# A change to a kernel

A Trainium2 kernel in raw Bass. Each change is traced through the code before it is run; then its result is given, and at the end why.

## The inputs

The reference program's inputs, by name, type and shape:

~~~text
x: float32 [1, 2048, 256]
ctx_1024: float32 [1, 1601, 256]
mask_Bx1xS2_bf1: bool [1, 1, 1601]
L0_attn_Wq: float32 [256, 256]
L0_attn_bq: float32 [256]
L0_attn_Wk: float32 [256, 256]
L0_attn_bk: float32 [256]
L0_attn_Wv: float32 [256, 256]
L0_attn_bv: float32 [256]
L0_attn_Wo: float32 [256, 256]
L0_attn_bo: float32 [256]
L0_attn_gamma: float32 [256]
L0_attn_beta: float32 [256]
L0_attn_W1: float32 [256, 1024]
L0_attn_b1: float32 [1024]
L0_attn_W2: float32 [1024, 256]
L0_attn_b2: float32 [256]
L0_xattn_Wq: float32 [256, 256]
L0_xattn_bq: float32 [256]
L0_xattn_Wk: float32 [256, 256]
L0_xattn_bk: float32 [256]
L0_xattn_Wv: float32 [256, 256]
L0_xattn_bv: float32 [256]
L0_xattn_Wo: float32 [256, 256]
L0_xattn_bo: float32 [256]
L0_ffn_wi: float32 [1024, 256]
L0_ffn_bi: float32 [1024]
L0_ffn_wo: float32 [256, 1024]
L0_ffn_bo: float32 [256]
L0_ffn_lora_A: float32 [8, 16, 256]
L0_ffn_lora_B: float32 [8, 1024, 16]
L0_ffn_gate_w: float32 [8, 256]
L0_ffn_gate_b: float32 [8]
L1_attn_qkv_w: float32 [768, 256]
L1_attn_qkv_b: float32 [768]
L1_attn_fc_w: float32 [256, 256]
L1_attn_fc_b: float32 [256]
L1_xattn_Wq: float32 [256, 256]
L1_xattn_bq: float32 [256]
L1_xattn_Wk: float32 [256, 256]
L1_xattn_bk: float32 [256]
L1_xattn_Wv: float32 [256, 256]
L1_xattn_bv: float32 [256]
L1_xattn_Wo: float32 [256, 256]
L1_xattn_bo: float32 [256]
L1_ffn_gate_w: float32 [256, 8]
L1_ffn_gate_b: float32 [8]
L1_ffn_w1: float32 [8, 256, 1024]
L1_ffn_b1: float32 [8, 1024]
L1_ffn_w2: float32 [8, 1024, 256]
L1_ffn_b2: float32 [8, 256]
~~~

## The kernel

This version passes the check below. Parts that the changes do not touch are left out, as marked.

~~~python
import concourse.bass as bass
from concourse import mybir
from contextlib import ExitStack
from functools import partial
F32 = mybir.dt.float32
BF16 = mybir.dt.bfloat16
U8 = mybir.dt.uint8
U32 = mybir.dt.uint32
I32 = mybir.dt.int32
ALU = mybir.AluOpType
ACT = mybir.ActivationFunctionType
AX = mybir.AxisListType
P = 128
S = 2048
D = 256
DT = D // P
# ... lines 17 to 20 left out
SH = 16
COLUMNS = 32
NSH = D // SH
GH = 4
NG = NSH // GH
QC = 512
NQ = S // QC
QT = QC // P
DFF = 1024
FT = DFF // P
E = 8
# ... lines 32 to 39 left out
BAND = 64
BAND_PARTS = ((0, P, 0), (P, 3 * P, 0), (3 * P, QC, P))
class Attention:
    def __init__(self, kind, keys, head_dim):
        self.kind, self.keys, self.head_dim = kind, keys, head_dim
        self.tiles = keys // P + (1 if kind == "band" else 0)
        self.halves = head_dim // SH
        self.heads = GH // self.halves
        self.units = self.heads // 2
        self.pairs = [len(self.key_tiles(c)) for c in range(NQ)]
        self.pairs_group = sum(self.pairs)
        self.jobs = [self.heads * QT * len(self.max_chunks(QT * c)) for c in range(NQ)]
        self.jobs_group = sum(self.jobs)
    def key_tiles(self, c):
        if self.kind == "band":
            return list(range(QT // 2))
        if self.kind == "causal":
            return list(range(min(self.tiles, QT * (c + 1))))
        return list(range(self.tiles))
    def first_query(self, c, kt):
        return max(kt - QT * c, 0) * P if self.kind == "causal" else 0
    def key_start(self, i):
        if self.kind == "band":
            return min(max(i * P - BAND, 0), self.keys - P)
        return i * P
    def max_chunks(self, t):
        if self.kind == "band":
            lo, hi = max(t * P - BAND, 0), min((t + 1) * P + BAND, S)
            return [(lo, hi - lo)]
        end = min(self.keys, (t + 1) * P) if self.kind == "causal" else self.keys
        return [(k, min(QC, end - k)) for k in range(0, end, QC)]
# ... lines 71 to 134 left out
def prepare(nc, t, c, x_tok, x_fm, masks, q_st, k_st, v_grp, load_weights):
    with ExitStack() as ctx:
        user = ctx.enter_context(nc.sbuf_tensor("user_mask", [1, CTX], U8))
        rows = ctx.enter_context(nc.sbuf_tensor("mask_rows", [1, 3, S], BF16))
        ones = ctx.enter_context(nc.sbuf_tensor("ones_bf", [P, P], BF16))
        done, s_x, s_user, s_rows, s_store, s_ones, s_ones_set, s_zeros = (
            ctx.enter_context(nc.semaphore(n)) for n in ("const_done", "load_x", "load_mask", "mask_rows",
# ... lines 142 to 205 left out
class RowNorm:
    def __init__(self, nc, name, sb, pb, sem, x_tok, x_fm, cst, gain=None):
# ... lines 208 to 212 left out
        self.ps = [pb(f"rn_ps{i}", [P, QC], F32) for i in range(2)] if x_fm is not None else None
# ... lines 214 to 220 left out
    def root(self, act, quad):
        q = slice(quad * 4, quad * 4 + 4)
# ... lines 223 to 225 left out
    def scale(self, dve, quad):
        q = slice(quad * 4, quad * 4 + 4)
# ... lines 228 to 252 left out
def load_stacks(sp, at, g, slot, q_st, k_st, parts_q, parts_k, s_load):
    for n, (qp, kp) in enumerate(zip(Q_PARTS, K_PARTS)):
        rows = slice(n, ROWS_SPLIT, len(Q_PARTS))
        for st, parts, part, length in ((q_st, parts_q, qp, S), (k_st, parts_k, kp, at.keys)):
            src = parts[part, bass.ds(g * GH * SH, GH * SH), 0:length]
# ... lines 258 to 260 left out
class GroupAhead:
    def __init__(self, nc, at, name, maxima, stacks, parts, s_load, mask, cst):
        self.at, self.maxima, self.stacks, self.parts, self.s_load, self.mask = at, maxima, stacks, parts, s_load, mask
# ... lines 264 to 276 left out
    def load(self, sp, part):
        if part == 0:
# ... lines 279 to 290 left out
class StepAhead:
# ... lines 292 to 302 left out
    def load(self, sp, part):
        self.maxima.load(sp, part)
# ... lines 305 to 312 left out
def project(nc, at, name, x_fm, kv_fm, kv_source, weights, value_rows, parts_q, parts_k, ahead, cst,
            clear_values=None):
    units = [(side, m, k, min(QC, n - k)) for m in range(DT) for side, n in ((0, S), (1, at.keys))
             for k in range(0, n, QC)]
    first = len(units) // DT
# ... lines 318 to 324 left out
    with ExitStack() as ctx:
        def sb(n, shape, dt):
            return ctx.enter_context(nc.sbuf_tensor(f"{name}_{n}", shape, dt))
# ... lines 328 to 335 left out
        ps_m = [ctx.enter_context(nc.psum_tensor(f"{name}_psm{i}", [P, QC], F32)) for i in range(2)]
        ps_v = ps_m + [ctx.enter_context(nc.psum_tensor(f"{name}_psv{i}", [P, QC], F32)) for i in range(2)]
# ... lines 338 to 344 left out
        def _(sp):
# ... lines 346 to 348 left out
            for u, (side, m, k, n) in enumerate(units):
# ... lines 350 to 355 left out
                dst = (parts_q, parts_k)[side]
# ... lines 357 to 364 left out
            for x in ahead.turn_at:
                if x >= entries_after(len(units) - 1).stop:
                    ahead.send(sp, x, s_read)
            for i in range(NS):
                sp.wait_ge(s_store[i], 16 * len(range(i, len(units), NS)))
            ahead.finish(sp)
        @block.tensor
        def _(pe):
            def entries(some):
                for x in some:
# ... lines 375 to 378 left out
                    ahead.product(pe, x, ps_m[x % 2], s_product)
# ... lines 380 to 389 left out
            for u, (side, m, k, n) in enumerate(units):
# ... lines 391 to 398 left out
                src = (x_fm, kv_fm)[side]
                if u >= NB:
                    pe.wait_ge(s_high, u - NB + 1)
                for t in range(DT):
                    mm = pe.matmul(ps[u % NB][:, 0:n], w_sb[:, side, t, m * P:(m + 1) * P], src[:, t, k:k + n],
# ... lines 404 to 406 left out
            entries(range(entries_after(len(units) - 1).stop, ahead.count))
        @block.scalar
        def _(act):
            act.wait_ge(weights.s_q, 32 * weights.loads)
            for u, (side, m, k, n) in enumerate(units):
# ... lines 412 to 414 left out
                act.activation(exact[:, u % 2, 0:n], ps[u % NB][:, 0:n], ACT.Identity,
                               bias=bias_sb[:, side, m:m + 1]).then_inc(s_exact, 1)
                if u >= NS:
                    act.wait_ge(s_store[u % NS], 16 * (u // NS))
                act.activation(parts[:, u % NS, 0, 0:n], ps[u % NB][:, 0:n], ACT.Identity,
                               bias=bias_sb[:, side, m:m + 1]).then_inc(s_high, 1)
        @block.gpsimd
        def _(pool):
# ... lines 423 to 427 left out
            for u, (side, m, k, n) in enumerate(units):
# ... lines 429 to 433 left out
        def _(dve):
            def low(u):
                n = units[u][3]
# ... lines 437 to 441 left out
            def entries(some):
                for x in some:
                    dve.wait_ge(s_product, x + 1)
                    ahead.reduce(dve, x, ps_m[x % 2], s_read, x + 1)
# ... lines 446 to 452 left out
            for u, (side, m, k, n) in enumerate(units):
# ... lines 454 to 466 left out
            low(len(units) - 1)
            entries(range(entries_after(len(units) - 1).stop, ahead.count))
class MaxStream:
    AHEAD = {"full": 84, "causal": 64, "band": 14}
    @staticmethod
    def sequence(at, groups):
        out, waiting = [], []
        for dg in range(groups):
            for c in range(NQ):
                jobs = [(h, a, i, k, n) for h in range(at.heads) for a in range(QT)
# ... lines 477 to 485 left out
    def windows(cls, at):
        one, two = cls.sequence(at, 1), cls.sequence(at, 2)
        ahead = cls.AHEAD[at.kind]
# ... lines 489 to 492 left out
    def spread(self, at):
        starts = {(0, c): sum(at.pairs[:c]) for c in range(NQ)}
        starts[(1, 0)] = at.pairs_group
        due = [(max(starts[step] - 1.5, 1), x + 1) for step, x in self.turn_at.items() if step in starts]
        due.append((at.pairs_group, len(self.entries)))
        knots = [(0, 0)]
        while knots[-1][0] < at.pairs_group:
# ... lines 500 to 506 left out
        self.places, done = [], 0
        for k in range(at.pairs_group):
# ... lines 509 to 513 left out
            self.places.append(row)
class BankRing:
    def __init__(self, at, body, end, turn_at, banks):
        self.banks = banks
        self.order = []
        for g in range(NG):
            stream, k = body if g < NG - 1 else end, 0
            for c in range(NQ):
                for i in range(at.pairs[c]):
                    self.order += [("max", g, x) for place in stream.places[k] for x in place]
                    if i == turn_at and g * NQ + c > 0:
                        self.order.append(("out", g * NQ + c - 1))
                    k += 1
        self.order.append(("out", NG * NQ - 1))
        self.index = {step: r for r, step in enumerate(self.order)}
    def bank(self, step):
        return self.banks[self.index[step] % len(self.banks)]
    def before(self, step):
        r = self.index[step] - len(self.banks)
        return self.order[r] if r >= 0 else None
    def same(self, groups):
        firsts = {self.index[("max", g, 0)] % len(self.banks) for g in groups}
        return len(firsts) == 1
class Maxima:
    def __init__(self, nc, at, name, sb, stacks, cst):
        self.at, self.cst = at, cst
        self.q_st, self.k_st = stacks
        self.columns = at.heads * QT
        self.part = sb(f"{name}_part_max", [P, self.columns, 4], F32)
# ... lines 543 to 549 left out
    def sent(self, engine, n):
        if type(n) is int and n < self.early:
            engine.wait_ge(self.s_early, 16 * self.at.heads * (n + 1))
        else:
            engine.wait_ge(self.s_sent, 16 * self.at.heads * (n + 1 - self.early))
    def product(self, pe, g, entry, bank, s_product):
        at, q_st, k_st, cst = self.at, self.q_st, self.k_st, self.cst
# ... lines 557 to 565 left out
        masked = at.kind == "band" or (at.kind == "causal" and k + w == (t + 1) * P)
        for half in range(at.halves):
            rows = ROW_MASK + 1 if half == 0 else ROWS_SPLIT
            j = at.halves * h + half
            for q in range(0, P, COLUMNS):
                start = t * P + q
                mm = pe.matmul(out[q:q + COLUMNS, :], q_st[0:rows, slot, j, start:start + COLUMNS],
                               k_st[0:rows, slot, j, k:k + w], start=(half == 0),
                               stop=(half == at.halves - 1 and not masked), skip_group_check=True)
        if masked:
            if at.kind == "band":
                m, edge = cst["band_q"][:, k - t * P + BAND:k - t * P + BAND + w], out
            else:
                m, edge = cst["causal_q"][:, :], bank[:, w - P:w]
            for q in range(0, P, COLUMNS):
                mm = pe.matmul(edge[q:q + COLUMNS, :], cst["ident_bf"][:, q:q + COLUMNS], m, start=False, stop=True,
                               skip_group_check=True)
        mm.then_inc(s_product, 1)
    def reduce(self, dve, g, entry, bank, s_read, count):
        dg, c = entry[1:3]
        n = (g + dg) * NQ + c
        if entry[0] == "turn":
            if not (type(n) is int and n == 0):
                self.sent(dve, n - 1)
            dve.tensor_copy(self.row[:, :], bank[:, :].bitcast(BF16)[0:self.columns, 0:P]).then_inc(s_read, 1)
            return
        h, a, i, k, w, last = entry[3:]
        dve.tensor_reduce(self.part[:, h * QT + a, i:i + 1], bank[:, 0:w], AX.X, ALU.max).then_inc(s_read, 1)
        if last:
            dve.wait_ge(s_read, count)
            dve.tensor_reduce(self.neg[:, :], self.part[:, :, 0:len(self.at.max_chunks(QT * c))], AX.X, ALU.max,
                              negate=True).then_inc(self.s_found, 1)
            dve.wait_ge(self.s_found, n + 1)
    def send(self, queue, s_sent, slot, c, s_read, count):
        queue.wait_ge(s_read, count)
        for h in range(self.at.heads):
            queue.dma_start(self.q_st[ROW_MAX:ROW_MAX + 1, bass.ds(slot, 1), self.at.halves * h,
                                   c * QC:(c + 1) * QC],
# ... lines 604 to 610 stand in the diff
    V_FIRST = 6 if at.kind == "band" else 2
    TURN_AT = 1 if at.kind == "band" else 2
    body.spread(at)
    end.spread(at)
    with ExitStack() as ctx:
        def sb(n, shape, dt):
            return ctx.enter_context(nc.sbuf_tensor(f"{name}_{n}", shape, dt))
        def pb(n, shape, dt):
            return ctx.enter_context(nc.psum_tensor(f"{name}_{n}", shape, dt))
        def sem(n):
            cst["semaphores"].append(nc.alloc_semaphore(f"{name}_{n}"))
            return cst["semaphores"][-1]
# ... lines 623 to 630 stand in the diff
        s_pv = sem("pv")
        s_vgrp = sem("vgrp")
        s_msc = sem("msc")
        s_mred = sem("mred")
        s_ocopy = sem("ocopy")
        s_turn = sem("turn")
        s_inv = sem("inv")
        s_norm = sem("norm")
        block = ctx.enter_context(nc.Block())
        def pairs_before(g, c):
            return g * at.pairs_group + sum(at.pairs[:c])
        def entries_before(g):
            return g * total
        def slot(g):
            return g % 2
        @block.sync
        def _(sp):
            load_closing(sp, *closing)
            with sp.Fori(0, NG - 1) as g:
                sp.wait_ge(s_load, 16 * LOADS * (g + 1))
                sp.wait_ge(s_pv, 2 + pairs_before(g, 0))
                load_stacks(sp, at, g + 1, slot(g + 1), q_st, k_st, parts_q, parts_k, s_load)
            sp.wait_ge(s_pv, 2 + pairs_before(NG, 0))
# ... lines 654 to 660 stand in the diff
            def group(g, stream):
                pool.wait_ge(s_pv, 2 + pairs_before(g, 0))
                for some in (slice(0, V_FIRST), slice(V_FIRST, at.tiles)):
                    pool.tensor_copy(v_grp[:, some, :, 0:SH],
                                     v_tok[:, some, bass.ds(g * GH * SH, GH * SH)]
                                     .rearrange("p t (j d) -> p t j d", d=SH)).then_inc(s_vgrp, 1)
                for (dg, c), x in stream.turn_at.items():
                    maxima.send(pool, maxima.s_sent, slot(g + dg), c, s_mred, entries_before(g) + x + 1)
            for g in range(NG):
                group(g, body if g < NG - 1 else end)
# ... lines 671 to 680 stand in the diff
                        for q in range(0, P, COLUMNS):
                            pe.matmul(bank[q:q + COLUMNS, hh, :], cst["ident_bf"][:, q:q + COLUMNS],
                                      cst["band_k"][:, edge, :], start=True, stop=True, skip_group_check=True)
                        for n, (lo, hi, q0) in enumerate(BAND_PARTS):
                            key, qs = at.key_start(t + n), t * P + q0
                            for half in range(HALVES):
                                rows = ROW_MAX + 1 if half == 0 else ROWS_SPLIT
                                j = HALVES * h + half
                                for q in range(0, P, COLUMNS):
                                    mm = pe.matmul(bank[q:q + COLUMNS, hh, lo:hi],
                                                   k_st[0:rows, bass.ds(slot(g), 1), j, key + q:key + q + COLUMNS],
                                                   q_st[0:rows, bass.ds(slot(g), 1), j, qs:qs + hi - lo],
                                                   start=False, stop=True, skip_group_check=True)
                    else:
                        q0 = at.first_query(c, kt)
                        for q in range(0, P, COLUMNS):
                            key = kt * P + q
                            mm = pe.matmul(bank[q:q + COLUMNS, hh, q0:QC],
                                           k_st[0:ROW_MAX + 1, bass.ds(slot(g), 1), h, key:key + COLUMNS],
                                           q_st[0:ROW_MAX + 1, bass.ds(slot(g), 1), h, c * QC + q0:(c + 1) * QC],
                                           start=True, stop=True, skip_group_check=True)
                        if at.kind == "causal" and kt >= QT * c:
# ... lines 703 to 711 stand in the diff
                    if c == 0:
# ... lines 713 to 719 stand in the diff
                    for part, (lo, hi, q0) in enumerate(BAND_PARTS):
                        a = 2 * kt * P + q0
                        for j in range(GH):
                            mm = pe.matmul(ps_o[32 * j:32 * j + 32, a:a + hi - lo], v_grp[:, t + part, j, :],
                                           prob[:, k % 2, j // HALVES, lo:hi], start=(i == 0 and part == 0),
                                           stop=(i == n - 1), skip_group_check=True)
                else:
                    q0 = at.first_query(c, kt)
                    for j in range(GH):
                        mm = pe.matmul(ps_o[32 * j:32 * j + 32, q0:QC], v_grp[:, kt, j, :],
                                       prob[:, k % 2, j, q0:QC],
                                       start=(i == 0), stop=(i == n - 1), skip_group_check=True)
                mm.then_inc(s_pv, 1)
            def bank_free(step):
                user = ring.before(step)
                if user is None:
                    return
                if user[0] == "out":
                    pe.wait_ge(s_norm, user[1] + 1)
                else:
                    pe.wait_ge(s_mred, entries_before(user[1]) + user[2] + 1)
            def turn_out(n):
                step = ("out", n)
                pe.wait_ge(s_ocopy, n + 2)
                bank_free(step)
                for a in range(QT):
                    mm = pe.transpose(ring.bank(step)[:, a * P:(a + 1) * P], o_raw[:, a * P:(a + 1) * P],
                                      cst["ident"][:, :])
                mm.then_inc(s_turn, 1)
            def group(g, stream, before):
                k = 0
                for c in range(NQ):
                    n = g * NQ + c
# ... lines 753 to 760 stand in the diff
                        if before is not None:
                            times_v(*before)
                        places[3]()
                        if i == TURN_AT and n > 0:
                            turn_out(n - 1)
                        before = (g, c, i, k, kt)
                        k += 1
                return before
            def entries(g, stream, place):
                for x in place:
                    stream_entry(g, stream, x)
            def stream_entry(g, stream, x):
                ahead = [i for i, e in enumerate(stream.entries) if e[1] == 1]
                if ahead and x == ahead[0]:
                    pe.wait_ge(s_load, 16 * LOADS * (g + 2))
                step = ("max", g, x)
                bank_free(step)
                maxima.product(pe, g, stream.entries[x], ring.bank(step), s_msc)
            before = None
            for g in range(NG):
                before = group(g, body if g < NG - 1 else end, before)
            times_v(*before)
            turn_out(NG * NQ - 1)
        @block.scalar
        def _(act):
            def copy_o(g, c):
                n = g * NQ + c
                act.wait_ge(s_pv, 2 + pairs_before(g, c + 1))
                act.wait_ge(s_turn, n + 1)
                act.activation(o_raw[:, :], ps_o[:, :], ACT.Copy).then_inc(s_ocopy, 1)
            def group(g, first=False):
                k = 0
                for c in range(NQ):
                    for i in range(at.pairs[c]):
                        pair = pairs_before(g, 0) + k
                        act.wait_ge(s_pv, pair + (2 if k == 0 and at.pairs_group % 2 else 1))
# ... lines 797 to 815 stand in the diff
            def normalise(g, c, like):
                gg, cc = (g - 1, NQ - 1) if c < 0 else (g, c)
                n = g * NQ + c
                bank = ring.bank(("out", like * NQ + c))
                heads = bank[:, :].rearrange("p (a j d) -> p a j d", a=QT, j=GH)
                dve.wait_ge(s_turn, n + 2)
                if like * NQ + c > 0:
                    dve.wait_ge(s_norm, n)
                dve.reciprocal(inv_den[:, :, :, :], heads[:, :, :, SH:SH + 1]).then_inc(s_inv, 1)
                dve.wait_ge(s_inv, n + 1)
                dve.tensor_tensor(o_tok[:, cc * QT:(cc + 1) * QT, bass.ds(gg * GH * SH, GH * SH)]
                                  .rearrange("p a (j d) -> p a j d", d=SH), heads[:, :, :, 0:SH],
                                  inv_den[:, :, :, :].to_broadcast((P, QT, GH, SH)), ALU.mult).then_inc(s_norm, 1)
            def group(g, stream, like):
                k = 0
                for c in range(NQ):
                    for i in range(at.pairs[c]):
                        for place in stream.places[k]:
                            for x in place:
                                count = entries_before(g) + x + 1
                                dve.wait_ge(s_msc, count)
                                maxima.reduce(dve, g, stream.entries[x], ring.bank(("max", like, x)), s_mred, count)
                        if i == TURN_AT and not (like == 0 and c == 0):
                            normalise(g, c - 1, like)
                        k += 1
            group(0, body, 0)
            if ring.same(range(1, NG - 1)):
                with dve.Fori(1, NG - 1) as g:
                    group(g, body, 1)
            else:
                for g in range(1, NG - 1):
                    group(g, body, g)
            group(NG - 1, end, NG - 1)
            normalise(NG, -1, NG)
# ... lines 850 to 855 left out
def close_attention(nc, name, x_tok, dst, x_fm, o_tok, closing, keep, cst):
    with ExitStack() as ctx:
        def sb(n, shape, dt):
            return ctx.enter_context(nc.sbuf_tensor(f"{name}_{n}", shape, dt))
        def pb(n, shape, dt):
            return ctx.enter_context(nc.psum_tensor(f"{name}_{n}", shape, dt))
# ... lines 862 to 866 left out
        ps_o = [pb(f"pso{i}", [P, QC], F32) for i in range(2)]
        ps_y = [pb(f"psy{i}", [P, QC], F32) for i in range(2)]
        s_turn, s_fm, s_mm, s_base, s_y = map(sem, ("turn", "fm", "mm", "base", "y"))
        norm = RowNorm(nc, name, sb, pb, sem, dst, x_fm, cst, gain)
# ... lines 871 to 943 left out
        self.at, self.name, self.keep, self.mask = at, name, keep, mask
        self.parts_q, self.parts_k, self.values = parts_q, parts_k, values
class Plan:
    LEAD = 5
    TURN_AT = 2
    def __init__(self, segments):
        self.segments = segments
        self.steps = [(si, c, g) for si in range(len(segments)) for c in range(NQ) for g in range(NG)]
        self.pairs, self.first = [], []
        for s, (si, c, g) in enumerate(self.steps):
            self.first.append(len(self.pairs))
            self.pairs += [(s, i, kt) for i, kt in enumerate(segments[si].at.key_tiles(c))]
# ... lines 956 to 958 left out
        self.out_at = [self.first[s + 1] + (self.TURN_AT if s + 1 < len(self.steps) else 1)
# ... lines 960 to 964 left out
    def place_entries(self):
        placed, waiting = [], []
        for s, (si, c, g) in enumerate(self.steps):
# ... lines 968 to 970 left out
            start, end = (self.first[s - 1] - self.LEAD, self.first[s] - self.LEAD) if s else (-1, -1)
            weight, all_weight = 0, sum(j[4] + 60 for j in jobs)
            for x, job in enumerate(jobs):
                position = start + (end - start) * weight / all_weight
# ... lines 975 to 983 left out
        self.places = [[[] for _ in range(4)] for _ in range(self.total)]
        for x, (position, _) in enumerate(placed):
            if position >= 0:
                self.places[int(position)][int(4 * (position % 1))].append(x)
# ... lines 988 to 997 left out
    def close_chunks(self, project_next):
        for k, (si, c) in enumerate(self.chunks):
            start = self.out_at[NG * k + NG - 1]
# ... lines 1001 to 1013 left out
    def unit(self, pair, side, m, k, n):
        u = len(self.unit_list)
        self.unit_list.append((side, m, k, n))
        self.tasks[pair].append(("unit", u))
        self.tasks[pair + 1].append(("low", u))
    def project_keys(self, at):
        units = [(m, k, min(QC, at.keys - k)) for m in range(DT) for k in range(0, at.keys, QC)]
        for u, (m, k, n) in enumerate(units):
# ... lines 1022 to 1025 left out
    def set_ring(self, banks):
        self.banks, self.order = banks, []
        for p in range(self.total + 32):
            if p < self.total:
                self.order += [("max", x) for place in self.places[p] for x in place]
# ... lines 1031 to 1038 left out
class StepMaxima:
    def __init__(self, nc, plan, name, sb, q_st, k_st, masks, cst):
# ... lines 1041 to 1043 left out
        self.part = sb(f"{name}_part_max", [P, GH * QT, 4], F32)
# ... lines 1045 to 1055 left out
    def load(self, sp, s):
        si, c, g = self.plan.steps[s]
        seg = self.plan.segments[si]
        heads = slice(g * GH * SH, (g + 1) * GH * SH)
# ... lines 1060 to 1064 left out
        for n, (qp, kp) in enumerate(zip(Q_PARTS, K_PARTS)):
            rows = slice(n, ROWS_SPLIT, len(Q_PARTS))
            sp.dma_start(self.keys[s % 3][rows, :, 0:keys],
                         seg.parts_k[kp, heads, 0:keys].rearrange("(j d) n -> d j n", d=SH))\
                .then_inc(self.s_load[s % 3], 16)
            sp.dma_start(self.queries[rows, start:start + GH * QC].rearrange("p (j n) -> p j n", j=GH),
                         seg.parts_q[qp, heads, c * QC:(c + 1) * QC].rearrange("(j d) n -> d j n", d=SH))\
# ... lines 1072 to 1088 left out
    def reduce(self, dve, x, bank, s_read, count):
# ... lines 1090 to 1096 left out
        dve.tensor_reduce(self.part[:, h * QT + a, i:i + 1], bank[:, 0:w], AX.X, ALU.max).then_inc(s_read, 1)
        if last:
            dve.wait_ge(s_read, count)
            dve.tensor_reduce(self.neg[:, :], self.part[:, :, 0:i + 1], AX.X, ALU.max,
# ... lines 1101 to 1114 left out
def decoder_attention(nc, name, plan, maxima, q_st, x_tok, x_fm, ctx_fm, t, cst):
# ... lines 1116 to 1119 left out
    with ExitStack() as ctx:
        def sb(n, shape, dt):
            return ctx.enter_context(nc.sbuf_tensor(f"{name}_{n}", shape, dt))
# ... lines 1123 to 1127 left out
        prob = sb("prob", [P, 2, GH, QC], F32)
# ... lines 1129 to 1143 left out
        ps_s = [ctx.enter_context(nc.psum_tensor(f"{name}_ps_s{i}", [P, QC], F32)) for i in range(3)]
        plan.set_ring([ctx.enter_context(nc.psum_tensor(f"{name}_ps_m{i}", [P, QC], F32)) for i in range(4)])
        ps_o = ctx.enter_context(nc.psum_tensor(f"{name}_ps_o", [P, QC], F32))
        s_scores, s_prob, s_pv, s_msc, s_mred, s_ocopy, s_turn, s_inv_den, s_norm = map(
            sem, ("scores", "prob", "pv", "msc", "mred", "ocopy", "turn", "inv_den", "norm"))
# ... lines 1149 to 1159 left out
        def _(sp):
            def stored(u):
                sp.wait_ge(s_store[u % 2], 16 * (u // 2 + 1))
            def load(s):
                si, c, g = plan.steps[s]
                sp.wait_ge(s_scores, GH * plan.first[s - 2])
                if si == 1:
                    for u, (side, m, k, n) in enumerate(plan.unit_list):
                        if m == g * GH * SH // P and (side == "k" or k == c * QC):
                            stored(u)
                maxima.load(sp, s)
            def store(u):
                side, m, k, n = plan.unit_list[u]
# ... lines 1173 to 1175 left out
                dst = segments[1].parts_q if side == "q" else segments[1].parts_k
# ... lines 1177 to 1202 left out
        def _(pe):
            def bank_free(step):
# ... lines 1205 to 1207 left out
                kind = user[0]
                if kind == "max":
                    pe.wait_ge(s_mred, user[1] - plan.ahead + 1)
                elif kind == "out":
                    pe.wait_ge(s_norm, user[1] + 1)
                elif kind == "turn":
                    pe.wait_ge(s_ofm, user[1] * QT + user[2] + 1)
                elif kind == "prod":
                    pe.wait_ge(s_y, user[1] * QT + user[2] + 1)
                elif kind == "fm":
                    pe.wait_ge(s_xfm, user[1] * QT + user[2] + 1)
                elif kind == "unit":
                    pe.wait_ge(s_high, user[1] + 1)
                elif kind == "v":
# ... lines 1222 to 1226 left out
            def scores(p, h):
                s, i, kt = plan.pairs[p]
                n = GH * p + h
                if n >= len(ps_s):
                    pe.wait_ge(s_prob, n - len(ps_s) + 1)
                for k in range(0, P, COLUMNS):
                    mm = pe.matmul(ps_s[n % len(ps_s)][k:k + COLUMNS, :],
                                   maxima.key(s, h, ROW_MAX + 1, kt * P + k, COLUMNS),
                                   maxima.query(s, h, ROW_MAX + 1, 0, QC), start=True, stop=True)
                mm.then_inc(s_scores, 1)
            def times_v(p):
                s, i, kt = plan.pairs[p]
# ... lines 1239 to 1243 left out
                pe.wait_ge(s_prob, GH * (p + 1))
                n = plan.first[s + 1] - plan.first[s]
                for j in range(GH):
                    mm = pe.matmul(ps_o[32 * j:32 * j + 32, :], value_block(segments[si].values, kt, g * GH + j),
                                   prob[:, p % 2, j, :], start=(i == 0), stop=(i == n - 1), skip_group_check=True)
                mm.then_inc(s_pv, 1)
# ... lines 1250 to 1257 left out
            def turn_tokens(step):
                k, a = step[1:]
                pe.wait_ge(s_norm, NG * (k + 1))
# ... lines 1261 to 1286 left out
            def unit_product(step):
                side, m, k, n = plan.unit_list[step[1]]
# ... lines 1289 to 1292 left out
                if side == "q":
                    pe.wait_ge(s_xfm, (k // QC + 1) * QT)
                bank_free(step)
                src = x_fm if side == "q" else ctx_sb
                for d in range(DT):
                    for q in range(0, P, COLUMNS):
                        start = m * P + q
                        mm = pe.matmul(plan.bank(step)[q:q + COLUMNS, 0:n],
                                       w_sb[:, 0 if side == "q" else 1, d, start:start + COLUMNS],
# ... lines 1302 to 1312 left out
            for p in range(plan.total + 32):
                if p < plan.total:
# ... lines 1315 to 1317 left out
                    scores(p, 0)
                    maxima_products(plan.places[p][0])
                    scores(p, 1)
                    scores(p, 2)
                    maxima_products(plan.places[p][1])
                    scores(p, 3)
                    maxima_products(plan.places[p][2])
                if 1 <= p <= plan.total:
                    times_v(p - 1)
                if p < plan.total:
                    maxima_products(plan.places[p][3])
# ... lines 1329 to 1343 left out
        def _(act):
            def copy_o(s):
                act.wait_ge(s_pv, plan.first[s + 1])
# ... lines 1347 to 1349 left out
            def exponentials(p):
                for h in range(GH):
                    n = GH * p + h
                    act.wait_ge(s_scores, n + 1)
                    if p >= 2 and h == 0:
                        act.wait_ge(s_pv, p - 1)
                    act.activation(prob[:, p % 2, h, :], ps_s[n % len(ps_s)][:, :], ACT.Exp,
                                   scale=scale).then_inc(s_prob, 1)
# ... lines 1358 to 1376 left out
            def split(step):
                u = step[1]
                side, m, k, n = plan.unit_list[u]
                bias = bias_sb[:, 0 if side == "q" else 1, m:m + 1]
# ... lines 1381 to 1435 left out
        def _(dve):
# ... lines 1437 to 1443 left out
            def normalise(s):
                si, c, g = plan.steps[s]
                k = s // NG
                heads = plan.bank(("out", s))[:, :].rearrange("p (a j d) -> p a j d", a=QT, j=GH)
# ... lines 1448 to 1452 left out
                dve.reciprocal(inv_den[:, :, :, :], heads[:, :, :, SH:SH + 1]).then_inc(s_inv_den, 1)
                dve.wait_ge(s_inv_den, s + 1)
                dve.tensor_tensor(o_tok[:, k % 2, :, g * GH * SH:(g + 1) * GH * SH]
                                  .rearrange("p a (j d) -> p a j d", d=SH), heads[:, :, :, 0:SH],
# ... lines 1457 to 1497 left out
            for p in range(plan.total + 32):
                if p < plan.total:
                    for place in plan.places[p]:
# ... lines 1501 to 1517 left out
def gelu_ffn(nc, name, x_tok, z_tok, x_fm, weights, load_next, cst):
    with ExitStack() as ctx:
        def sb(n, shape, dt):
            return ctx.enter_context(nc.sbuf_tensor(f"{name}_{n}", shape, dt))
        def pb(n, shape, dt):
            return ctx.enter_context(nc.psum_tensor(f"{name}_{n}", shape, dt))
# ... lines 1524 to 1529 left out
        ps_h = [pb(f"psh{i}", [P, QC], F32) for i in range(4)]
        ps_y = [pb(f"psy{i}", [P, QC], F32) for i in range(2)]
        s_up, s_h, s_dn, s_y, s_base = map(sem, ("up", "h", "dn", "y", "base"))
        norm = RowNorm(nc, name, sb, pb, sem, x_tok, x_fm, cst)
# ... lines 1534 to 1606 left out
def route(nc, name, x_fm, weights, cols, gates, top, sums, spread, cst, load_more=lambda sp: None):
    lora = cols > E
    with ExitStack() as ctx:
        def sb(n, shape, dt):
            return ctx.enter_context(nc.sbuf_tensor(f"{name}_{n}", shape, dt))
# ... lines 1612 to 1697 left out
        def _(act):
            act.wait_ge(s_delta, 2)
            act.activation(delta[:, :, :], delta[:, :, :], ACT.Exp).then_inc(s_exp, 1)
# ... lines 1701 to 1706 left out
def lora_ffn(nc, name, x_tok, x_fm, gates, top, sums, spread, weights, load_next, cst):
    with ExitStack() as ctx:
        def sb(n, shape, dt):
            return ctx.enter_context(nc.sbuf_tensor(f"{name}_{n}", shape, dt))
# ... lines 1711 to 1726 left out
        UNITS = NQ * FT
# ... lines 1728 to 1731 left out
        def _(pe):
# ... lines 1733 to 1756 left out
            for u in range(UNITS):
# ... lines 1758 to 1767 left out
            second(UNITS - 1)
# ... lines 1769 to 1774 left out
        def _(act):
            act.wait_ge(s_w, 48)
            for u in range(UNITS):
# ... lines 1778 to 1795 left out
        def _(dve):
# ... lines 1797 to 1813 left out
            for u in range(UNITS):
# ... lines 1815 to 1828 left out
def place_tokens(nc, name, x_tok, gates, slots, tile_expert, x_slots, s_zero, s_scatter, cst, load_more):
    C = 2 * NT
    with ExitStack() as ctx:
        def sb(n, shape, dt):
            return ctx.enter_context(nc.sbuf_tensor(f"{name}_{n}", shape, dt))
# ... lines 1834 to 1836 left out
        before = sb("before", [P, P], F32)
# ... lines 1838 to 1844 left out
        end = sb("end", [P, E], F32)
# ... lines 1846 to 1864 left out
        def _(dve):
# ... lines 1866 to 1876 left out
            src, side, n = total[:, :, :], 0, 1
            while n < C:
                dst = upto[:, side, :, :]
                link(dve.tensor_copy(dst[:, 0:n, :], src[:, 0:n, :]))
                link(dve.tensor_tensor(dst[:, n:C, :], src[:, n:C, :], src[:, 0:C - n, :], ALU.add))
                src, side, n = dst, 1 - side, 2 * n
# ... lines 1883 to 1889 left out
            link(dve.tensor_copy(end[:, 0:1], tiles[:, 0:1]))
            for e in range(1, E):
                link(dve.tensor_tensor(end[:, e:e + 1], end[:, e - 1:e], tiles[:, e:e + 1], ALU.add))
            link(dve.tensor_tensor(base[:, :], end[:, :], tiles[:, :], ALU.subtract))
# ... lines 1894 to 1903 left out
            link(dve.tensor_tensor(
                past[:, :, :],
                ladder[0:1, 0:EXPERT_TILES].rearrange("p (n o) -> p n o", o=1).to_broadcast((1, EXPERT_TILES, E)),
                end[0:1, :].rearrange("p (o e) -> p o e", o=1).to_broadcast((1, EXPERT_TILES, E)), ALU.is_ge))
# ... lines 1908 to 1933 left out
def expert_ffn(nc, name, x_tok, top, slots, tile_expert, x_slots, y_slots, weights, s_expert, s_biases, s_scatter, out,
# ... lines 1935 to 1939 left out
    with ExitStack() as ctx:
        def sb(n, shape, dt):
            return ctx.enter_context(nc.sbuf_tensor(f"{name}_{n}", shape, dt))
# ... lines 1943 to 1950 left out
        part = sb("part", [P, 2, NT], F32)
# ... lines 1952 to 1967 left out
        s_part, s_first, s_sum, s_out = map(sem, ("part", "first", "sum", "out"))
# ... lines 1969 to 1977 left out
        def _(sp):
# ... lines 1979 to 1987 left out
            with sp.Fori(0, N - 2) as i:
# ... lines 1989 to 1998 left out
        def _(pe):
# ... lines 2000 to 2006 left out
            def up(i, first=False):
# ... lines 2008 to 2012 left out
                for hh in range(HALF):
                    for m in range(DT):
                        mm = pe.matmul(ps_h[hh][:, :], x_cols[:, m, :],
                                       w1_sb[:, bass.ds(e, 1), m, hh * QC:(hh + 1) * QC],
                                       start=(m == 0), stop=(m == DT - 1))
                    mm.then_inc(s_up, 1)
            def turn_h(i, first=False):
                for hh in range(HALF):
                    pe.wait_ge(s_hrow, HALF * i + hh + 1)
                    if not first:
                        pe.wait_ge(s_hcol, FT * i + FH * hh - FH)
                    for f in range(FH):
                        mm = pe.transpose(ps_t[hh][:, f * P:(f + 1) * P], h_rows[:, hh, f * P:(f + 1) * P],
# ... lines 2026 to 2038 left out
            with pe.Fori(0, N - 2) as i:
# ... lines 2040 to 2049 left out
        def _(act):
# ... lines 2051 to 2068 left out
            with act.Fori(0, N - 2) as i:
# ... lines 2070 to 2075 left out
        def _(pool):
            pool.sem_inc(s_y, 1)
            pool.sem_inc(s_stored, 16)
            for e in range(E):
                pool.wait_ge(s_expert[e], 32)
                pool.sem_inc(s_resident, 1)
# ... lines 2082 to 2090 left out
        def _(dve):
            dve.tensor_scalar(part[:, 1, :], top[:, :], 1.0, None, ALU.add).then_inc(s_part, 1)
            dve.wait_ge(s_part, 1)
            dve.reciprocal(part[:, 0, :], part[:, 1, :]).then_inc(s_part, 1)
            dve.wait_ge(s_part, 2)
            dve.tensor_tensor(part[:, 1, :], part[:, 0, :], top[:, :], ALU.mult).then_inc(s_part, 1)
            dve.wait_ge(s_biases, 32)
            def copy_h(i, first=False):
                for hh in range(HALF):
                    dve.wait_ge(s_up, HALF * i + hh + 1)
                    if not first:
                        dve.wait_ge(s_hturn, HALF * i + hh - 1)
                    dve.tensor_copy(h_rows[:, hh, :], ps_h[hh][:, :]).then_inc(s_hrow, 1)
# ... lines 2104 to 2110 left out
            with dve.Fori(0, N - 1) as i:
# ... lines 2112 to 2115 left out
            for t in range(NT):
                dve.wait_ge(s_two[t % DEPTH], 32 * (t // DEPTH + 1))
                dve.scalar_tensor_tensor(out=x_tok[:, t, :], in0=y_two[:, t % DEPTH, 0, :],
                                         scalar=part[:, 0, t:t + 1], in1=x_tok[:, t, :], op0=ALU.mult,
                                         op1=ALU.add).then_inc(s_first, 1)
                dve.wait_ge(s_first, t + 1)
                dve.scalar_tensor_tensor(out=x_tok[:, t, :], in0=y_two[:, t % DEPTH, 1, :],
                                         scalar=part[:, 1, t:t + 1], in1=x_tok[:, t, :], op0=ALU.mult,
# ... lines 2124 to 2129 left out
def decoder_kernel(nc, t, out):
    nc.disable_value_cache = True
    with ExitStack() as ctx:
        def sb(name, shape, dt, c=ctx):
            return c.enter_context(nc.sbuf_tensor(name, shape, dt))
# ... lines 2135 to 2162 left out
        def attention(at, name, kv_source, mask, keep, dst, gamma=None, beta=None, behind=lambda sp: None):
# ... lines 2164 to 2194 left out
        attention(Attention("causal", CTXP, 16), "x0", t["ctx_fm"], 1, 1, x_tok, behind=load_lora)
# ... lines 2196 to 2275 left out
def kernel(**inputs):
# ... lines 2277 to 2281 left out
    for name, a in _layout(inputs).items():
        a = np.ascontiguousarray(a)
        arrays[f"in_{name}"] = a
        t[name] = nc.dram_tensor(f"in_{name}", a.shape, mybir.dt.from_np(a.dtype), kind="ExternalInput").ap()
    out = nc.dram_tensor("out", (S, D), F32, kind="ExternalOutput").ap()
# ... lines 2287 to 2289 left out
~~~

## The check

Each version is built for the chip and then run in the instruction-level simulator with its race detector on. The run must end, and the outputs must be finite and agree with the reference within bounds. A version can fail by a data race, a semaphore race, a deadlock, NaN or inf, wrong values, a read of memory that it has not written, or a refusal by the build. The simulator fills memory that was never written with NaN and refuses most reads of bytes that still belong to an earlier tile.

## Change 1, to the kernel above

~~~diff
--- before.py
+++ after.py
@@ -604,7 +604,10 @@
                          self.row[h * QT:(h + 1) * QT, :]).then_inc(s_sent, 16)
 def attend(nc, at, name, v_tok, parts_q, parts_k, o_tok, stacks, maxima, s_load, closing, cst, behind):
     scale = float(at.head_dim) ** -0.5
-    HEADS, UNITS, HALVES = at.heads, at.units, at.halves
+    HEADS, HALVES = at.heads, at.halves
+    SINGLE = at.kind == "causal"
+    UNIT_HEADS, SCORE_BANKS, RING_BANKS = (1, 3, 4) if SINGLE else (2, 2, 3)
+    UNITS = HEADS // UNIT_HEADS
     q_st, k_st, v_grp = stacks
     _, body, end = MaxStream.windows(at)
     total = len(body.entries)
@@ -623,8 +626,8 @@
         inv_den = sb("inv_den", [P, QT, GH, 1], F32)
         o_raw = sb("o_raw", [P, QC], F32)
         prob = sb("prob", [P, 2, HEADS, QC], F32)
-        ps_s = [pb(f"ps_s{i}", [P, 2, QC], F32) for i in range(2)]
-        ring = BankRing(at, body, end, TURN_AT, [pb(f"ps_m{i}", [P, QC], F32) for i in range(3)])
+        ps_s = [pb(f"ps_s{i}", [P, UNIT_HEADS, QC], F32) for i in range(SCORE_BANKS)]
+        ring = BankRing(at, body, end, TURN_AT, [pb(f"ps_m{i}", [P, QC], F32) for i in range(RING_BANKS)])
         ps_o = pb("ps_o", [P, QC], F32)
         s_scores = sem("scores")
         s_prob = sem("prob")
@@ -654,7 +657,7 @@
             behind(sp)
         @block.gpsimd
         def _(pool):
-            pool.sem_inc(s_prob, 2)
+            pool.sem_inc(s_prob, SCORE_BANKS)
             pool.sem_inc(s_pv, 2)
             pool.sem_inc(s_ocopy, 1)
             pool.sem_inc(s_turn, 1)
@@ -671,10 +674,10 @@
         @block.tensor
         def _(pe):
             def scores(g, c, k, kt, u, un, between):
-                bank = ps_s[k % 2 if UNITS == 1 else u]
+                bank = ps_s[un % SCORE_BANKS]
                 pe.wait_ge(s_prob, un + 1)
-                for hh in range(2):
-                    h = 2 * u + hh
+                for hh in range(UNIT_HEADS):
+                    h = UNIT_HEADS * u + hh
                     if at.kind == "band":
                         t = QT * c + 2 * kt
                         edge = 1 if t == 0 else 2 if t + 2 == NT else 0
@@ -703,9 +706,11 @@
                             for q in range(0, P, COLUMNS):
                                 mm = pe.matmul(bank[q:q + COLUMNS, hh, q0:q0 + P], cst["ident_bf"][:, q:q + COLUMNS],
                                                cst["causal_k"][:, :], start=False, stop=True, skip_group_check=True)
-                    if hh == 0:
+                    if hh == 0 and not SINGLE:
                         between()
                 mm.then_inc(s_scores, 1)
+                if SINGLE:
+                    between()
             def times_v(g, c, i, k, kt):
                 if i == 0:
                     pe.wait_ge(s_ocopy, g * NQ + c + 1)
@@ -713,7 +718,7 @@
                         pe.wait_ge(s_vgrp, 2 * g + 1)
                 if c == (1 if at.kind == "band" else 0) and i == (0 if at.kind == "band" else V_FIRST):
                     pe.wait_ge(s_vgrp, 2 * g + 2)
-                pe.wait_ge(s_prob, 2 + UNITS * (pairs_before(g, 0) + k + 1))
+                pe.wait_ge(s_prob, SCORE_BANKS + UNITS * (pairs_before(g, 0) + k + 1))
                 n = at.pairs[c]
                 if at.kind == "band":
                     t = QT * c + 2 * kt
@@ -753,8 +758,11 @@
                     maxima.sent(pe, n)
                     for i, kt in enumerate(at.key_tiles(c)):
                         places = [partial(entries, g, stream, place) for place in stream.places[k]]
+                        turns = [places[0], places[1]]
+                        if SINGLE:
+                            turns = [places[0], lambda: None, places[1], lambda: None]
                         for u in range(UNITS):
-                            scores(g, c, k, kt, u, UNITS * (pairs_before(g, 0) + k) + u, places[u])
+                            scores(g, c, k, kt, u, UNITS * (pairs_before(g, 0) + k) + u, turns[u])
                         if UNITS == 1:
                             places[1]()
                         places[2]()
@@ -797,19 +805,24 @@
                         for u in range(UNITS):
                             un = UNITS * pair + u
                             act.wait_ge(s_scores, un + 1)
-                            bank = ps_s[k % 2 if UNITS == 1 else u]
+                            bank = ps_s[un % SCORE_BANKS if SINGLE else k % 2 if UNITS == 1 else u]
                             q0 = at.first_query(c, at.key_tiles(c)[i])
-                            act.activation(prob[:, k % 2, 2 * u:2 * u + 2, q0:QC], bank[:, :, q0:QC], ACT.Exp,
+                            heads = slice(UNIT_HEADS * u, UNIT_HEADS * (u + 1))
+                            act.activation(prob[:, k % 2, heads, q0:QC], bank[:, :, q0:QC], ACT.Exp,
                                            scale=scale).then_inc(s_prob, 1)
                         if i == 0 and not (first and c == 0):
                             copy_o(g, c - 1)
                         k += 1
-            act.wait_ge(s_prob, 2)
+            act.wait_ge(s_prob, SCORE_BANKS)
             act.wait_ge(s_ocopy, 1)
             act.wait_ge(s_turn, 1)
             group(0, first=True)
-            with act.Fori(1, NG) as g:
-                group(g)
+            if SINGLE:
+                for g in range(1, NG):
+                    group(g)
+            else:
+                with act.Fori(1, NG) as g:
+                    group(g)
             copy_o(NG, -1)
         @block.vector
         def _(dve):
~~~

### Trace

1. The hunks, in order.
 - Constants: SINGLE is true for causal only. UNIT_HEADS, SCORE_BANKS, RING_BANKS become 1, 3, 4 for causal and 2, 2, 3 otherwise; UNITS = HEADS // UNIT_HEADS.
 - PSUM: `ps_s` holds SCORE_BANKS tensors of `[P, UNIT_HEADS, QC]`; the ring gets RING_BANKS banks.
 - Pool: the start value of `s_prob` is SCORE_BANKS.
 - PE `scores`: bank `un % SCORE_BANKS`, head index, and `between()` after the increment for causal.
 - PE `times_v`: the wait on `s_prob` uses SCORE_BANKS.
 - PE `group`: `turns` replaces `places[u]`.
 - ACT: bank, head slice, initial wait, and an unrolled group loop for causal.

2. Is there PSUM for this? Before: 2 × 2 banks of `ps_s`, 3 ring, 1 `ps_o`, 8 in all. Causal after: 3 × 1 + 4 + 1 = 8. Band and full: 4 + 3 + 1 = 8. The Trainium skill gives 8 banks of 2 KiB per partition, and [P, 1, 512] fp32 is exactly one. It fits.

3. Do the other kinds change? Band, with one unit per pair: `pairs` is 2 per chunk, 8 per group, so `un = 8g + k` and `un % 2` equals `k % 2`, the bank ACT still takes. With two units, `un = 2(...) + u`, so `un % 2 = u`. `turns = [places[0], places[1]]` gives the old places. These kinds are unchanged.

4. Causal operand shapes. `head_dim` is 16, so `halves = 1`, `heads = 4`, UNITS = 4. `h = u`, `hh = 0`, `bank[q:q+32, 0, q0:QC]` is written. ACT reads `bank[:, :, q0:QC]`, shape [128, 1, n], into `prob[:, k % 2, u:u+1, q0:QC]`, the same shape. All four heads are written before `times_v` reads `prob[:, k % 2, j, q0:QC]`.

5. Can the two engines disagree on the bank? PE loops `for g in range(NG)`, so `un` is a Python integer. ACT for causal now loops in Python too, and uses the same `un % 3` with the same formula. Units 0, 1, 2, 3 take banks 0, 1, 2, 0 on both.

6. Score bank reuse. `pe.wait_ge(s_prob, un + 1)` with a start of 3: units 0, 1, 2 need 1, 2, 3 and pass. Unit 3 needs 4, so one exponential, unit 0's, is complete, and bank 0 is free. Unit 7 needs 8, so exponentials 0 to 4 are done; bank 1 was last read by unit 4. No overwrite. ACT's `wait_ge(s_prob, SCORE_BANKS)` orders pool's increment before any of ACT's, so no mixture meets the small waits. `times_v` of pair 0 waits 3 + 4 = 7: all four exponentials.

7. Ring order. The order lists places 0, 1, 2, 3 of a pair, then `out` at i = 2. PE runs places[0] after unit 0, places[1] after unit 2, places[2], `times_v`, places[3], then `turn_out`. The order matches with four banks. DVE takes banks from the same index, and `ring.same` compares groups 1 and 2 modulo the new length, falling back to a Python loop. Consistent.

8. What is new about the wait in step 6: four units now share three banks, so the last unit of a pair depends on an exponential of the same pair. Before, two units on two buffers with start 2: unit `2p + 1` needed `2p` exponentials done, all of earlier pairs. Now unit `4p + 3` needs `3 + done >= 4p + 4`, so done >= 4p + 1: unit 0 of pair p itself. What does that exponential wait for?

9. ACT: `act.wait_ge(s_pv, pair + (2 if k == 0 and at.pairs_group % 2 else 1))`, `s_pv` starting at 2. Ordinary pair p: pv completions >= p - 1, so `times_v` of pairs 0 to p - 2. PE issues `times_v(p - 2)` during pair p - 1, before the scores of p. Pair 1 needs 0 completions; pair 2 needs `times_v(0)`, issued in pair 1. No cycle there. `copy_o(g, c - 1)` needs the last pair of c - 1, whose `times_v` follows the scores of the first pair of c; ACT has by then been given all four exponentials, so that also moves.

10. The other branch: k = 0 with odd `pairs_group`. The wait is pair + 2, so pv completions >= pair, including `times_v(pair - 1)`. This is needed because both pairs use `prob` slot 0 (k = pairs_group - 1 is even). Where is `times_v(pair - 1)` on PE? In `group`, all `scores(...)` for the pair run first, then places[2], then `times_v(*before)`. So at the first pair of group 1, p = pairs_group: PE is held at unit 3 for exponential unit 0 of p; that exponential is held for `times_v(p - 1)`; `times_v(p - 1)` stands behind unit 3 on PE. The Trainium skill states matmuls run in program order, so nothing passes. That is a cycle. In group 0, k = 0 needs 2, met by the initial value.

11. Is `pairs_group` odd? It is the sum over c of min(tiles, 4(c + 1)). Full is 4 × tiles, even; band is 8. Only causal can be odd: tiles 5, 7, 13, 15 give 19, 25, 37, 39; tiles 16 gives 40. `CTXP` is set on an omitted line. The printed odd branch can serve no kind but causal, and `min(QC, n - k)` in `project` allows for keys that are not a multiple of 512. Both point to odd without proving it. With even parity step 9 covers every pair.

12. Unrolled ACT loop: `group(g)` with integer g gives `copy_o(g, -1)`, n = 4g - 1, the same numbers as the loop. The moved `between()` follows `mm.then_inc(s_scores, 1)`, where `mm` is still the scores' last matmul.

13. Weighing. Banks, counts and ring close. The one fault found is the cycle of steps 8 to 10, certain at the start of group 1 if the causal `pairs_group` is odd. The existence of the odd branch, useless to the other kinds, makes that the likelier case. The forecast is a deadlock in the causal attention; should the parity be even, the riskiest access is the reuse of bank `un % 3`, closed by `pe.wait_ge(s_prob, un + 1)`.

Verdict before the run: it deadlocks (chance of passing: 36 in 100).

### Result

The version deadlocked.

~~~text
DeadlockException: Deadlock detected!
simulate(): machine quiescent with 43 timeline(s) still parked — deadlock:
  core 0 I-10599: parked on SemWait { wait: SyncWait { sync_type: semaphore, id: 145, ant_name: Some("x0_att_prob"), wait_mode: sem_ge_imm, wait_value: Some(152), wait_reg: None }, receive_overhead_ns: 29 }
  core 0 I-17018: parked on SemWait { wait: SyncWait { sync_type: semaphore, id: 146, ant_name: Some("x0_att_pv"), wait_mode: sem_ge_imm, wait_value: Some(39), wait_re
~~~

## Trying a fix

Step 10 found this cycle. `x0_att_prob` >= 152 is PE at unit 151, the fourth of pair 37; `x0_att_pv` >= 39 is ACT's odd branch, 37 + 2. The cut message fits `pairs_group` 37. Alternating `prob` by global pair removes the need for that extra count.

~~~diff
--- before.py
+++ after.py
@@ -733,5 +733,5 @@
                     for j in range(GH):
                         mm = pe.matmul(ps_o[32 * j:32 * j + 32, q0:QC], v_grp[:, kt, j, :],
-                                       prob[:, k % 2, j, q0:QC],
+                                       prob[:, (pairs_before(g, 0) + k) % 2, j, q0:QC],
                                        start=(i == 0), stop=(i == n - 1), skip_group_check=True)
                 mm.then_inc(s_pv, 1)
@@ -802,5 +802,5 @@
                     for i in range(at.pairs[c]):
                         pair = pairs_before(g, 0) + k
-                        act.wait_ge(s_pv, pair + (2 if k == 0 and at.pairs_group % 2 else 1))
+                        act.wait_ge(s_pv, pair + 1)
                         for u in range(UNITS):
                             un = UNITS * pair + u
@@ -809,5 +809,5 @@
                             q0 = at.first_query(c, at.key_tiles(c)[i])
                             heads = slice(UNIT_HEADS * u, UNIT_HEADS * (u + 1))
-                            act.activation(prob[:, k % 2, heads, q0:QC], bank[:, :, q0:QC], ACT.Exp,
+                            act.activation(prob[:, (pair if SINGLE else k) % 2, heads, q0:QC], bank[:, :, q0:QC], ACT.Exp,
                                            scale=scale).then_inc(s_prob, 1)
                         if i == 0 and not (first and c == 0):
~~~

Pair 37 now writes `prob` slot 1, last read by `times_v` of pair 35; `s_pv` >= 38 covers that read, and PE issued it before the scores of pair 37. Both engines use integer pair numbers for causal. Band and full have even groups, so their slots and waits stay. No storage is added. The remaining risk is a fault later in the four-bank ring or on a left-out line; it looks small. Chance of passing: 88 in 100.

The patched version passed the check.

The run confirms that the causal attention gets past the start of group 1 and that the outputs agree; the patched version was not run on a chip. The patch cures the fault: it removes the need for the later `times_v`. It gives up no buffer and no part of the change. The new `prob` index and the lower wait were tested only together, so neither is proven alone. By the code each needs the other: the new index alone leaves the cycle, and the lower wait alone lets ACT write `prob` slot 0 for pair 37 before `times_v` of pair 36 has read it.

## Why change 1 failed

Rule, from the code: a wait must not need an instruction that stands, on its own engine, behind another wait which only work after the first wait can meet.

The odd wait also stands in the passing kernel. There two units start from 2, and unit 2p + 1 needs only 2p exponentials, all of earlier pairs.

A chip would likely hang too (not run): the Trainium skill names an unsatisfiable set of semaphore waits as a cause of hangs.

The trace in hindsight. The forecast was right, by the true cause. Steps 8 and 10 decided it, and both hold. Step 11 rested on `CTXP`, which stands on a left-out line, and left the parity open; the run settles the count as 37, which 13 tiles give: 4 + 8 + 12 + 13. The patched version bears the cause out, since the cycle went once the first exponential of a group no longer needed the `times_v` of the pair just before.

To carry over. When score units per pair outnumber the score buffers, recompute how many exponentials of the same pair the last unit needs, and follow what the first of them waits for, above all at a group boundary with an odd pair count.
